# A change to a kernel

A Trainium2 kernel in raw Bass. Each change is traced through the code before it is run; then its result is given, and at the end why.

## The inputs

From the reference program:

~~~python
kernel_name = 'mk_decoder_preln_d1_seqx_r8_5ca915'
~~~

The reference program's inputs, by name, type and shape:

~~~text
x: float32 [8, 256, 128]
ctx_1024: float32 [8, 256, 128]
L0_attn_latent_queries: float32 [1, 64, 16, 8]
L0_attn_W_k: float32 [128, 128]
L0_attn_W_v: float32 [128, 128]
L0_attn_W_g: float32 [1024, 128]
L0_attn_W_p: float32 [128, 128]
L0_xattn_igate_kernel: float32 [384, 4]
L0_xattn_igate_bias: float32 [4]
L0_xattn_fgate_kernel: float32 [384, 4]
L0_xattn_fgate_bias: float32 [4]
L0_xattn_rms_scale: float32 [32]
L0_ffn_gate_w: float32 [8, 128]
L0_ffn_we_gate: float32 [8, 128, 128]
L0_ffn_we_up: float32 [8, 128, 128]
L0_ffn_we_down: float32 [8, 128, 128]
L0_ffn_ws_gate: float32 [256, 128]
L0_ffn_ws_up: float32 [256, 128]
L0_ffn_ws_down: float32 [128, 256]
~~~

## The kernel

This version passes the check below. Parts that the changes do not touch are left out, as marked.

~~~python
from contextlib import ExitStack
import numpy as np
import concourse.bass as bass
from concourse import mybir
ALU = mybir.AluOpType
ACT = mybir.ActivationFunctionType
AX_X = mybir.AxisListType.X
F32 = mybir.dt.float32
BF16 = mybir.dt.bfloat16
U32 = mybir.dt.uint32
F32R = mybir.dt.float32r
B, T, C = 8, 256, 128
P = 128
TT = T // P
NT = B * TT
H, L, D = 16, 64, 8
HP = H // 2
NH, HD = 4, 32
BH = B * NH
E, I = 8, 128
NSH = 2
CAP = 640
BLK = 4
NB = NT // BLK
WV = 2 * D + 1
VCOLS = HP * TT * WV
LN_EPS = 1e-5
RMS_EPS = 1e-6
ATTN_DVE_STEPS = 15
MIX_DVE_STEPS = 8
NEG = -1.0e30
WARM = 16
def constants():
# ... lines 34 to 39 left out
    return {
# ... lines 41 to 43 left out
        "latent_mask": np.tile(latent, (1, 8)).astype(np.float32),
        "causal_mask": np.where(i[:, None] <= i[None, :], 0.0, NEG).astype(np.float32),
        "before": (i[:, None] < i[None, :]).astype(np.float32),
        "expert_ids": np.tile(np.repeat(np.arange(E), NT)[None, :], (P, 1)).astype(np.float32),
    }
class Chain:
    def __init__(self, eng, sem):
        self.eng, self.sem, self.total, self.base, self.k = eng, sem, 0, 0, 0
    def loop(self, t, per):
        self.total += self.k
        self.base, self.per, self.k = self.total + t * per, per, 0
    def end(self, n):
        assert self.k == self.per, f"steps in the loop: {self.k}"
        self.total += n * self.per
        self.base, self.k = self.total, 0
    def count(self, ins):
        self.k += 1
        ins.then_inc(self.sem, 1)
    def wait(self):
        self.eng.wait_ge(self.sem, self.base + self.k)
    def step(self, ins):
        self.count(ins)
        self.wait()
def decoder_layer(nc, a, out):
    scale = 1.0 / float(np.sqrt(D))
    qk_scale = 1.0 / float(np.sqrt(HD))
    with ExitStack() as ctx:
        def sb(name, shape, dt=F32):
            return ctx.enter_context(nc.sbuf_tensor(name, shape, dt))
        def pb(name, shape):
            return ctx.enter_context(nc.psum_tensor(name, shape, F32))
        def sem(name):
            return ctx.enter_context(nc.semaphore(name))
# ... lines 77 to 96 left out
        before, before_b = sb("before_s", [P, P]), sb("before_b", [P, P], BF16)
# ... lines 98 to 106 left out
        ve1, ve2, ve3 = (sb(f"ve{i}", [P, TT]) for i in (1, 2, 3))
        rs1, rs2, rs3 = (sb(f"rs{i}", [P, TT]) for i in (1, 2, 3))
        nb1, nb2, nb3 = (sb(f"nb{i}", [P, TT]) for i in (1, 2, 3))
        xn1, xn2, xn3 = (sb(f"xn{i}", [P, TT, C]) for i in (1, 2, 3))
        xnT, xkT = sb("xnT", [C, T]), sb("xkT", [C, P])
        xn_hi, xn_lo = sb("xn_hi", [C, T], F32R), sb("xn_lo", [C, T], F32R)
# ... lines 113 to 151 left out
        ps3, ps4 = pb("ps3", [P, 512]), pb("ps4", [P, 512])
# ... lines 153 to 164 left out
        var1_v, var2_v, var3_v = sem("var1_v"), sem("var2_v"), sem("var3_v")
        rs1_p, rs2_p, rs3_p = sem("rs1_p"), sem("rs2_p"), sem("rs3_p")
        xn1_a, xn2_a, xn3_a = sem("xn1_a"), sem("xn2_a"), sem("xn3_a")
        kT_v, v_a, gsub_v, ssub_v, at_v, lat_v, wn_v, x1_v = (sem(n) for n in ("kT_v", "v_a", "gsub_v", "ssub_v", "at_v", "lat_v", "wn_v", "x1_v"))
        kkv_v, gt_mm, gT_a, gates_mm, gr_a, flog_a, m_v, em_a, emT_mm, emT_a, cs_v, gi_p, giT_mm, giT_a, neg_v, dif_p = (
            sem(n) for n in ("kkv_v", "gt_mm", "gT_a", "gates_mm", "gr_a", "flog_a", "m_v", "em_a", "emT_mm", "emT_a", "cs_v", "gi_p", "giT_mm", "giT_a", "neg_v", "dif_p"))
        d_mm, qk_mm, d_a, c_v, pv_mm, hs_a, ht_mm = (sem(n) for n in ("d_mm", "qk_mm", "d_a", "c_v", "pv_mm", "hs_a", "ht_mm"))
        var4_v, y_v, y2_p, x2_p, x3_mm, x3_a = (
            sem(n) for n in ("var4_v", "y_v", "y2_p", "x2_p", "x3_mm", "x3_a"))
# ... lines 174 to 192 left out
        GROUPS = (range(0, B - 2), range(B - 2, B))
# ... lines 194 to 217 left out
        def _(pool):
# ... lines 219 to 235 left out
            def scale_bias(var_ready, b, mv, ve, rs, nb, applied, done):
                pool.wait_ge(var_ready, b + 1)
                if isinstance(b, int) and b > 0:
                    pool.wait_ge(applied, b)
                own.count(pool.tensor_tensor(nb, mv[:, :, 0], minus[:], ALU.mult))
                own.step(pool.tensor_tensor(ve, mv[:, :, 1], ln_eps[:], ALU.add))
                own.step(pool.tensor_tensor(rs, ve, mhalf[:, 0:TT], ALU.pow))
                pool.tensor_tensor(nb, nb, rs, ALU.mult).then_inc(done, 1)
            mh4 = mhalf[:].rearrange("p (n h) -> p n h", n=TT)
            def low_part(b):
                pool.wait_ge(xnT_a, b + 1)
                pool.tensor_tensor(xn_lo[:], xnT[:], xn_hi[:].bitcast(F32), ALU.subtract).then_inc(xnlo_p, 1)
            def attn_step(t, front=True, nxt=True, tail=True):
                if front:
                    low_part(t + 1)
                if nxt:
                    scale_bias(var1_v, t + 2, mv1, ve1[:], rs1[:], nb1[:], xn1_a, rs1_p)
                if tail:
                    scale_bias(var2_v, t - 1, mv2, ve2[:], rs2[:], nb2[:], xn2_a, rs2_p)
            scale_bias(var1_v, 0, mv1, ve1[:], rs1[:], nb1[:], xn1_a, rs1_p)
            low_part(0)
# ... lines 257 to 270 left out
            def key_rows(i):
                pool.wait_ge(cs_v, i + 1)
                if i:
                    pool.wait_ge(giT_mm, i)
                pool.tensor_tensor(gi[:], gr[i][0:BH, :], cs[:], ALU.subtract).then_inc(gi_p, 1)
                pool.wait_ge(gi_p, i + 1)
                own.step(pool.tensor_tensor(dif[:], gi[:, P:T], gi[:, 0:P], ALU.subtract))
                own.step(pool.tensor_copy(dif3[i][0:BH, :], dif[:]))
                own.step(pool.tensor_tensor(dif_r[:], dif[:], dif3[i][0:BH, :], ALU.subtract))
            def key_low(i):
                own.step(pool.tensor_copy(dif_b[:], dif_r[:]))
                own.step(pool.tensor_copy(dif3[i][BH:2 * BH, :], dif_b[:]))
                pool.tensor_tensor(dif3[i][2 * BH:3 * BH, :], dif_r[:], dif_b[:], ALU.subtract).then_inc(dif_p, 1)
                pool.wait_ge(dif_p, i + 1)
# ... lines 285 to 288 left out
            def mix_step(t):
                b = t - 2
                if 0 <= b < B:
                    pool.wait_ge(var4_v, b + 1)
                    own.step(pool.tensor_tensor(ve4[:], v4[:], rms_eps[:], ALU.add))
                    own.step(pool.tensor_tensor(rs4[:], ve4[:], mh4, ALU.pow))
                    pool.wait_ge(y_v, b + 1)
                    pool.tensor_tensor(y2.rearrange("p n (h d) -> p (n h) d", h=NH), y1[:].rearrange("p n (h d) -> p (n h) d", h=NH),
                                       rs4[:].rearrange("p n h -> p (n h)").unsqueeze(2).to_broadcast([P, TT * NH, HD]),
                                       ALU.mult).then_inc(y2_p, 1)
                    pool.wait_ge(y2_p, b + 1)
                    pool.tensor_tensor(x[:, tiles(b), :], x[:, tiles(b), :], y2, ALU.add).then_inc(x2_p, 1)
                if 0 <= t - 3 < B:
                    scale_bias(var3_v, t - 3, mv3[(t - 3) % 2], ve3[:], rs3[:], nb3[:], xn3_a, rs3_p)
            for t in range(B + 3):
                mix_step(t)
# ... lines 305 to 308 left out
            def sum_experts(k, first, experts=E):
                for e in range(1, experts):
                    pool.wait_ge(yw_v, k * E + e + 1)
                    if e > 1:
                        pool.wait_ge(acc_p, k * (E - 1) + e - 1)
                    elif not first:
                        pool.wait_ge(fin_v, k)
                    pool.tensor_tensor(acc[:], acc[:] if e > 1 else yw[0][:], yw[e % 2][:], ALU.add).then_inc(acc_p, 1)
# ... lines 317 to 321 left out
        def _(act):
# ... lines 323 to 327 left out
            def copy_gates(b):
                act.wait_ge(gt_mm, b + 1)
                if isinstance(b, int) and b >= GROUPS[1][0]:
                    act.wait_ge(gates_mm, 1)
                act.copy(gT[:].rearrange("p n (g b h) -> p (n g) b h", g=2, b=B)[:, :, bass.ds(b, 1), :],
                         gates_ps.rearrange("p (a o h) -> p a o h", o=1, h=NH)).then_inc(gT_a, 1)
            def gate_rows(i):
                act.wait_ge(gates_mm, i + 1)
                act.wait_ge(rows_ld, 16 * len(rows_loads))
                act.activation(gr[i][:], group_rows, ACT.Identity, bias=gate_bias[:]).then_inc(gr_a, 1)
            def log_parts(i):
                f = slice(BH, 2 * BH)
                act.wait_ge(gr_a, i + 1)
                own.step(act.activation(f_abs[f, :], gr[i][f, :], ACT.Abs))
                own.step(act.activation(f_exp[f, :], f_abs[f, :], ACT.Exp, scale=-1.0))
                act.activation(f_log[f, :], f_exp[f, :], ACT.Ln, bias=1.0).then_inc(flog_a, 1)
            def exp_m(i):
                act.wait_ge(m_v, i + 1)
                if i:
                    act.wait_ge(emT_mm, i)
                act.activation(em[:], m_row[:], ACT.Exp, scale=-1.0).then_inc(em_a, 1)
            def exp_gates(b, n, first):
                act.wait_ge(gsub_v, 2 * b + n + 1)
                if not first:
                    act.wait_ge(et_mm, 2 * b + n - 1)
                act.activation(g_exp[:, n, :], g_sub[:, n, :], ACT.Exp, scale=scale).then_inc(ge_a, 1)
            def copy_xnT(b):
                act.wait_ge(xn_mm, b + 1)
                act.copy(xkT[:].rearrange("c (n t) -> c n t", n=TT), ps3[:, 0:T].rearrange("c (n t) -> c n t", n=TT)[:, :, 0:L])
                act.copy(xn_hi[:], ps3[:, 0:T])
                act.copy(xnT[:], ps3[:, 0:T]).then_inc(xnT_a, 1)
            def normalise(t, rs, nb, xn, ready, done):
                act.wait_ge(ready, t + 1)
                for n in range(TT):
                    ins = act.activation(xn[:, n, :], x[:, t * TT + n, :], ACT.Identity, bias=nb[:, n:n + 1], scale=rs[:, n:n + 1])
                ins.then_inc(done, 1)
            normalise(0, rs1, nb1, xn1, rs1_p, xn1_a)
            copy_xnT(0)
            act.wait_ge(zero_p, 1)
            def copy_qT(b):
                act.wait_ge(q_mm, b + 1)
                act.copy(qT[:, toks(b)], ps3[:, T:2 * T]).then_inc(qT_a, 1)
            def step(t, front=True, nxt=True, tail=True, q=True):
                if front:
                    act.wait_ge(kT_v, t + 1)
                    if tail:
                        act.wait_ge(at_mm, t)
                    vps = ps3[:, 2 * P:3 * P].rearrange("q (p j) -> q p j", p=HP)
                    va = vaug[:, 0:HP * TT * WV].rearrange("q (p n j) -> q p n j", p=HP, n=TT)
                    act.copy(va[0:64, :, 0, 0:2 * D], vps[0:64])
                    act.copy(va[64:128, :, 1, 0:2 * D], vps[64:128]).then_inc(v_a, 1)
                if q:
                    normalise(t - 2, rs2, nb2, xn2, rs2_p, xn2_a)
                if nxt:
                    normalise(t + 1, rs1, nb1, xn1, rs1_p, xn1_a)
                if front and not tail:
                    exp_gates(t, 0, True)
                if front:
                    act.wait_ge(ssub_v, t + 1)
                    if tail:
                        act.wait_ge(pt_mm, t)
                    act.activation(prob[:], s_sub[:], ACT.Exp, scale=scale).then_inc(p_a, 1)
                if tail:
                    act.wait_ge(wt_mm, t)
                    act.copy(wu[:].rearrange("p g t -> p (g t)"), ps4[:]).then_inc(wu_a, 1)
                if q:
                    copy_qT(t - 2)
                if front and tail:
                    exp_gates(t, 0, False)
                if q:
                    copy_gates(t - 2)
                def copy_pT():
                    act.wait_ge(pt_mm, t + 1)
                    if tail:
                        act.wait_ge(at_mm, t)
                    act.copy(pT[:], ps1[:]).then_inc(pT_a, 1)
                def copy_wnT():
                    act.wait_ge(wn_mm, t)
                    act.copy(wnT[:], ps4[:, 0:T]).then_inc(wnT_a, 1)
                def copy_eT(n, ps):
                    act.wait_ge(et_mm, 2 * t + n + 1)
                    act.copy(eT[:, :, n * P:(n + 1) * P], ps[:].rearrange("p (h t) -> p h t", h=HP)).then_inc(eT_a, 1)
                gates_first = not tail
                if nxt:
                    act.wait_ge(g_mm, 2 * t + 2)
                    copy_xnT(t + 1)
                elif front:
                    copy_pT()
                    gate_rows(0)
                    copy_wnT()
                    log_parts(0)
                    exp_gates(t, 1, False)
                if front:
                    if tail:
                        act.wait_ge(wt_mm, t)
                    if gates_first:
                        copy_eT(0, ps0)
                    if nxt:
                        copy_pT()
                    if not gates_first:
                        copy_eT(0, ps0)
                if tail and nxt:
                    copy_wnT()
                if front:
                    if nxt:
                        exp_gates(t, 1, not tail)
                    copy_eT(1, ps2)
            step(0, tail=False, q=False)
            step(1, q=False)
            with act.Fori(2, B - 1) as t:
                step(t)
            step(B - 1, nxt=False)
            def copy_xT(b):
                act.wait_ge(x3_mm, b + 1)
                act.copy(xT[:, toks(b)], ps3[:, 0:T])
                act.copy(x_hi[:, toks(b)], ps3[:, 0:T]).then_inc(x3_a, 1)
            def copy_q_last(b):
                act.wait_ge(q_mm, b + 1)
                act.copy(qT[:, toks(b)], ps3[:, T:2 * T]).then_inc(qT_a, 1)
            def decays(b, h):
                act.wait_ge(d_mm, NH * b + h + 1)
                if b:
                    act.wait_ge(c_v, NH * (b - 1) + h + 1)
                act.wait_ge(giT_a, group_of(b) + 1)
                act.activation(decay[:, h, :], halves(ps0, h)[:, 0:T + P], ACT.Exp, bias=giT[:, NH * b + h:NH * b + h + 1]).then_inc(d_a, 1)
            group_cols = lambda i: slice(NH * GROUPS[i][0], NH * GROUPS[i][-1] + NH)
            def copy_gi(i):
                act.wait_ge(giT_mm, i + 1)
                act.copy(giT[:, group_cols(i)], ps3[:, 2 * T - BH:2 * T][:, group_cols(i)]).then_inc(giT_a, 1)
            def copy_em(i):
                act.wait_ge(emT_mm, i + 1)
                act.copy(emT[:, :, group_cols(i)],
                         ps3[:, T:T + TT * BH].rearrange("p (n r) -> p n r", n=TT)[:, :, group_cols(i)]).then_inc(emT_a, 1)
            def evacuate(b):
                act.wait_ge(pv_mm, b + 1)
                if b:
                    act.wait_ge(ht_mm, b)
                act.activation(hs[:], ps3[:, 0:T], ACT.Identity, scale=rms_c[:])
                act.activation(sqT, ps3[:, 0:T], ACT.Square)
                act.copy(ss, ps3[:, T:2 * T]).then_inc(hs_a, 1)
            def mix_step(t, after=None):
                if 1 <= t <= 2:
                    copy_gates(B - 3 + t)
                if t < B:
                    decays(t, 2)
                    decays(t, 3)
                if t == 2:
                    gate_rows(1)
                if t >= 4:
                    normalise(t - 4, rs3, nb3, xn3, rs3_p, xn3_a)
                if 1 <= t <= B:
                    evacuate(t - 1)
                if t == 2:
                    log_parts(1)
                if t + 1 < B:
                    decays(t + 1, 0)
                    decays(t + 1, 1)
                if after:
                    after()
                if t == 1:
                    copy_q_last(B - 1)
                if t == 4:
                    exp_m(1)
                if t >= 4:
                    copy_xT(t - 4)
                if t == 4:
                    copy_gi(1)
                    copy_em(1)
            exp_m(0)
            copy_gi(0)
            decays(0, 0)
            decays(0, 1)
            act.wait_ge(wt_mm, B)
            act.copy(wu[:].rearrange("p g t -> p (g t)"), ps4[:]).then_inc(wu_a, 1)
            decays(0, 2)
            decays(0, 3)
            normalise(B - 2, rs2, nb2, xn2, rs2_p, xn2_a)
            act.wait_ge(wn_mm, B)
            act.copy(wnT[:], ps4[:, 0:T]).then_inc(wnT_a, 1)
            copy_em(0)
            decays(1, 0)
            decays(1, 1)
            copy_q_last(B - 2)
            normalise(B - 1, rs2, nb2, xn2, rs2_p, xn2_a)
            def silu(n, par):
                act.wait_ge(gu_mm, n + 1)
                if not (isinstance(n, int) and n < 2):
                    act.wait_ge(hh_v, n - 1)
                act.activation(si[par][:], halves(ps0, par), ACT.Silu).then_inc(si_a, 1)
            for t in range(1, B - 1):
                mix_step(t)
            mix_step(B - 1, after=lambda: silu(0, 0))
            mix_step(B, after=lambda: silu(1, 1))
            normalise(B - 3, rs3, nb3, xn3, rs3_p, xn3_a)
            silu(2, 0)
            copy_xT(B - 3)
            silu(3, 1)
            silu(4, 0)
            normalise(B - 2, rs3, nb3, xn3, rs3_p, xn3_a)
            copy_xT(B - 2)
            normalise(B - 1, rs3, nb3, xn3, rs3_p, xn3_a)
            silu(5, 1)
            copy_xT(B - 1)
            act.wait_ge(lsub_v, 1)
            act.activation(lexp, lsub, ACT.Exp).then_inc(lexp_a, 1)
            for n in range(6, NSH * NB):
                silu(n, n % 2)
            with act.Fori(0, NB) as k:
                for e in range(E):
                    silu(routed(k, e), e % 2)
        @block.vector
        def _(dve):
            own = Chain(dve, dve_own)
            tt = dve.tensor_tensor
            def stats(b, bn):
                for n in range(TT):
                    own.count(dve.bn_stats(bn[:, n, :], x[:, b * TT + n, :]))
            def moments(bn, mv, done):
                for n in range(TT):
                    ins = dve.bn_aggr(mv[:, n, :], bn[:, n, :])
                    if n < TT - 1:
                        own.count(ins)
                ins.then_inc(done, 1)
            dve.wait_ge(x0_ld, 16)
            stats(0, bn1)
            own.wait()
            moments(bn1, mv1, var1_v)
            for j in range(2):
                half = slice(512 * j, 512 * j + 512)
                if j == 0:
                    dve.wait_ge(wg_ld, 16)
                dve.tensor_copy(wg_hi[:, half], wg[:, half]).then_inc(wghi_v, 1)
            for j in range(2):
                half = slice(512 * j, 512 * j + 512)
                dve.wait_ge(wghi_v, j + 1)
                tt(wg_lo[:, half], wg[:, half], wg_hi[:, half].bitcast(F32), ALU.subtract).then_inc(wglo_v, 1)
            dve.wait_ge(ident_ld, 16)
            own.step(dve.tensor_copy(ident_b[:], ident[:]))
            eye = ident[:].rearrange("p (h l) -> p h l", h=2)
            own.step(tt(rep_b[:].rearrange("p (h l) -> p h l", h=2), eye[:, 0:1, :].to_broadcast([P, 2, L]),
                        eye[:, 1:2, :].to_broadcast([P, 2, L]), ALU.add))
            dve.wait_ge(mask_ld, 16 * len(mask_loads))
            own.step(dve.tensor_copy(latent_mask_b[:], latent_mask[:]))
            own.step(dve.tensor_copy(causal_b[:], causal[:]))
            own.step(dve.tensor_copy(before_b[:], before[:]))
            dve.tensor_copy(pick_h[:], ident[:].rearrange("p (h d) -> p h d", h=NH)[:, :, 0]).then_inc(const_v, 1)
            dve.tensor_reduce(ones_h[:], ident[:].rearrange("p (h d) -> p h d", h=NH), AX_X, ALU.add).then_inc(const_v, 1)
            for part in range(3):
                dve.tensor_copy(pick[BH * part:BH * part + BH], ident[0:BH, 0:BH]).then_inc(const_v, 1)
            def subtract_max(ps, n_groups, mx, dst, ready, count, used, used_count, done):
                dve.wait_ge(ready, count)
                if used is not None:
                    dve.wait_ge(used, used_count)
                v = ps[:].rearrange("p (g l) -> p g l", g=n_groups)
                own.step(dve.tensor_reduce(mx, v, AX_X, ALU.max))
                tt(dst.rearrange("p (g l) -> p g l", g=n_groups), v, mx.unsqueeze(2).to_broadcast([P, n_groups, L]),
                   ALU.subtract).then_inc(done, 1)
            def keys(b, nxt=True):
                if nxt:
                    stats(b + 1, bn1)
                dve.wait_ge(kv_mm, b + 1)
                if not (isinstance(b, int) and b == 0):
                    dve.wait_ge(s_mm, b)
                own.step(tt(k1[:], ps3[:, 0:P], cos[:], ALU.mult))
                own.step(tt(k2[:], ps3[:, P:2 * P], sin[:], ALU.mult))
                tt(kT[:], k1[:], k2[:], ALU.add).then_inc(kT_v, 1)
                if nxt:
                    moments(bn1, mv1, var1_v)
            def weights(t):
                dve.wait_ge(wtr_mm, t)
                w = ps4[:].rearrange("p (g j) -> p g j", j=32)
                own.step(dve.reciprocal(w_rden[:].rearrange("p (g h) -> p g h", h=2), w[:, :, 2 * D:2 * D + 2]))
                tt(wn[:].rearrange("p n (g h d) -> p (n g) h d", h=2, d=D),
                   w[:, :, 0:2 * D].rearrange("p g (h d) -> p g h d", h=2),
                   w_rden[:].rearrange("p (g h) -> p g h", h=2).unsqueeze(3).to_broadcast([P, TT * HP, 2, D]),
                   ALU.mult).then_inc(wn_v, 1)
            def attn_residual(t):
                dve.wait_ge(pr_mm, t)
                tt(x[:, tiles(t - 1), :], x[:, tiles(t - 1), :], ps4[:, 0:T].rearrange("p (n c) -> p n c", n=TT),
                   ALU.add).then_inc(x1_v, 1)
                dve.wait_ge(x1_v, t)
            def step(t, front=True, nxt=2, tail=True, rows=None):
                first = not tail
                if front:
                    if first:
                        subtract_max(ps0, H, g_max[:, 0, :], g_sub[:, 0, :], g_mm, 2 * t + 1,
                                     None if first else ge_a, 2 * t - 1, gsub_v)
                    subtract_max(ps1, 16, s_max[:], s_sub[:], s_mm, t + 1, None if first else p_a, t, ssub_v)
                    if not first:
                        subtract_max(ps0, H, g_max[:, 0, :], g_sub[:, 0, :], g_mm, 2 * t + 1,
                                     None if first else ge_a, 2 * t - 1, gsub_v)
                if tail:
                    weights(t)
                if front:
                    subtract_max(ps2, H, g_max[:, 1, :], g_sub[:, 1, :], g_mm, 2 * t + 2,
                                 None if first else ge_a, 2 * t, gsub_v)
                if nxt:
                    keys(t + 1, nxt=nxt == 2)
                if front:
                    dve.wait_ge(at_mm, t + 1)
                    av = ps1[:].rearrange("q (p w) -> q p w", p=HP)
                    den = av[:, :, 0:TT * WV].rearrange("q p (n j) -> q p n j", n=TT)[:, :, :, 2 * D]
                    own.step(dve.reciprocal(a_rden[:], den))
                    for h2 in range(2):
                        r = slice(64 * h2, 64 * h2 + 64)
                        chunks = av[r, :, 0:TT * WV].rearrange("q p (n j) -> q p n j", n=TT)
                        ins = tt(a_n[r], chunks[:, :, :, D * h2:D * h2 + D], a_rden[r].unsqueeze(3).to_broadcast([64, HP, TT, D]), ALU.mult)
                        if h2 < 1:
                            own.count(ins)
                    ins.then_inc(at_v, 1)
                if tail and not rows:
                    attn_residual(t)
                if front:
                    own.wait()
# ... lines 642 to 644 left out
                    own.count(tt(lat[0:64, :, 0:D], a_n[0:64, :, 0, :], a_n[0:64, :, 1, :], ALU.add))
                if tail and not rows:
                    stats(t - 1, bn2)
                    own.wait()
# ... lines 649 to 658 left out
            def scan_rows(i):
                dve.wait_ge(flog_a, i + 1)
                own.step(dve.scalar_tensor_tensor(out=logf[:], in0=gr[i][f, :], scalar=0.0, in1=f_log[f, :],
                                                  op0=ALU.min, op1=ALU.subtract))
                if i:
                    dve.wait_ge(gi_p, i)
                dve.tensor_tensor_scan(cs[:], logf[:], zeros[:], 0.0, ALU.add, ALU.add).then_inc(cs_v, 1)
                if i:
                    dve.wait_ge(em_a, i)
                dve.tensor_tensor_scan(m_row[:], logf[:], gr[i][0:BH, :], -3.0e38, ALU.add, ALU.max).then_inc(m_v, 1)
            def neg_rows(i):
                dve.wait_ge(m_v, i + 1)
                own.step(tt(neg[:], cs[:], m_row[:], ALU.subtract))
                own.step(dve.tensor_copy(neg3[i][0:BH, 0:T], neg[:]))
                own.step(tt(neg_r[:], neg[:], neg3[i][0:BH, 0:T], ALU.subtract))
            def neg_low(i):
                own.step(dve.tensor_copy(neg3[i][BH:2 * BH, 0:T], neg_r[:]))
                own.step(tt(neg3[i][2 * BH:3 * BH, 0:T], neg_r[:], neg3[i][BH:2 * BH, 0:T], ALU.subtract))
                dve.tensor_copy(neg3[i][:, T:T + P], neg3[i][:, P:T]).then_inc(neg_v, 1)
# ... lines 678 to 694 left out
            def low_part(b):
                dve.wait_ge(x3_a, b + 1)
                tt(x_lo[:, toks(b)], xT[:, toks(b)], x_hi[:, toks(b)].bitcast(F32), ALU.subtract).then_inc(xlo_v, 1)
            def weigh(b, h):
                dve.wait_ge(qk_mm, b + 1)
                dve.wait_ge(d_a, NH * b + h + 1)
                if b > 1 and h == 0:
                    dve.wait_ge(pv_mm, b - 1)
                dve.scalar_tensor_tensor(out=cc[b % 2][:, h, :], in0=score_bank(h)[:, 0:T + P], scalar=qk_scale,
                                         in1=decay[:, h, :], op0=ALU.mult, op1=ALU.mult).then_inc(c_v, 1)
# ... lines 705 to 719 left out
            def mixed_moments(b):
                dve.wait_ge(x2_p, b + 1)
                stats(b, bn3)
                own.wait()
                if b > 1:
                    dve.wait_ge(rs3_p, b - 1)
                moments(bn3, mv3[b % 2], var3_v)
            def mix_step(t):
                if t < B:
                    for h in range(NH):
                        weigh(t, h)
                if t >= 5:
                    low_part(t - 5)
                if 1 <= t <= B:
                    normaliser(t - 1)
                if t >= 2:
                    mixed_moments(t - 2)
                if t == 2:
                    scan_rows(1)
                if t == 3:
                    neg_rows(1)
                if t == 4:
                    neg_low(1)
# ... lines 743 to 755 left out
            def hidden(n, slot):
                dve.wait_ge(si_a, n + 1)
                if not (isinstance(n, int) and n < 4):
                    dve.wait_ge(dn_mm, n - 3)
                tt(hh[slot], halves(ps1, slot), si[slot % 2], ALU.mult).then_inc(hh_v, 1)
            def add_shared(k):
                dve.wait_ge(dn_mm, NSH * (k + 1))
                dve.wait_ge(xn3_a, min(B, (k + 1) * BLK // TT))
                xb = x[:, k * BLK:(k + 1) * BLK, :]
                tt(xb, xb, halves(ps2, 1).rearrange("p (n c) -> p n c", n=BLK), ALU.add).then_inc(sx_v, 1)
# ... lines 766 to 819 left out
            def places():
                dve.wait_ge(cnt_mm, 1)
                flat = lambda v: v.rearrange("p e n -> p (e n)")
                own.step(dve.tensor_copy(flat(tot), ps4[:, 3 * P:4 * P]))
                own.step(dve.tensor_tensor_scan(flat(pre), flat(carry[:]), flat(tot), 0.0, ALU.mult, ALU.add))
                own.step(tt(flat(pre), flat(pre), flat(tot), ALU.subtract))
                own.step(tt(flat(pos), ps4[:, 2 * P:3 * P], flat(pre), ALU.add))
                dve.scalar_tensor_tensor(out=comb, in0=pos, scalar=float(CAP), in1=ow,
                                         op0=ALU.is_lt, op1=ALU.mult).then_inc(comb_v, 1)
                dve.wait_ge(sx_v, NB)
                dve.wait_ge(comb_v, 1)
            def weighted(k, e, first=False):
                dve.wait_ge(dn_mm, routed(k, e) + 1)
                if not first or e >= 2:
                    dve.wait_ge(acc_p, k * (E - 1) + max(e - 2, 1) if e >= 2 else k * (E - 1))
                tt(yw[e % 2], halves(ps2, e).rearrange("p (n c) -> p n c", n=BLK),
                   comb[:, e, bass.ds(k * BLK, BLK)].unsqueeze(2).to_broadcast([P, BLK, C]), ALU.mult).then_inc(yw_v, 1)
            def finish(k):
                xb = x[:, bass.ds(k * BLK, BLK), :]
                dve.wait_ge(acc_p, (k + 1) * (E - 1))
                tt(xb, xb, acc, ALU.add).then_inc(fin_v, 1)
            def experts(k, first):
                for e in range(0, E, 2):
                    if e or not first:
                        hidden(routed(k, e), e % 4)
                        hidden(routed(k, e + 1), e % 4 + 1)
# ... lines 846 to 850 left out
                    if e:
                        weighted(k, e - 2, first)
                        weighted(k, e - 1, first)
                    elif not first:
                        weighted(k - 1, E - 2)
                        weighted(k - 1, E - 1)
# ... lines 857 to 869 left out
        def _(pe):
            mm = pe.matmul
            def gates_of(b):
                pe.wait_ge(rows_ld, 16 * len(rows_loads))
                pe.wait_ge(kkv_v, 1)
                pe.wait_ge(qT_a, b + 1)
                for n in range(TT):
                    cols = bass.ds(b * T + n * P, P)
                    out_n = gates_ps[:, 2 * NH * n:2 * NH * n + 2 * NH].rearrange("p (g h) -> p g h", g=2)
                    mm(out_n, ctxT[:, cols], gate_cols(kk), start=True, stop=False)
                    ins = mm(out_n, qT[:, cols], gate_cols(kq), start=False, stop=True)
                ins.then_inc(gt_mm, 1)
            def gate_rows(i):
                pe.wait_ge(gT_a, GROUPS[i][-1] + 2)
                for n in range(TT):
                    ins = pe.transpose(ps3[0:2 * BH, n * P:n * P + P], gT[:, n, :], ident[:])
                ins.then_inc(gates_mm, 1)
            def transpose_em(i):
                pe.wait_ge(em_a, i + 1)
                for n in range(TT):
                    ins = pe.transpose(ps3[:, T + n * BH:T + (n + 1) * BH], em[:, n * P:(n + 1) * P], ident[0:BH, 0:BH])
                ins.then_inc(emT_mm, 1)
            def transpose_gi(i):
                pe.wait_ge(gi_p, i + 1)
                pe.transpose(ps3[:, 2 * T - BH:2 * T], gi[:, 0:P], ident[0:BH, 0:BH]).then_inc(giT_mm, 1)
            def transpose_xn(b):
                pe.wait_ge(xn1_a, b + 1)
                for n in range(TT):
                    ins = pe.transpose(ps3[:, n * P:(n + 1) * P], xn1[:, n, :], ident[:])
                ins.then_inc(xn_mm, 1)
# ... lines 900 to 905 left out
            def keys_values(b):
                pe.wait_ge(xnT_a, b + 1)
                mm(ps3[:, 0:P], wk[:], xkT[:], start=True, stop=True)
                mm(ps3[:, P:2 * P], wkr[:], xkT[:], start=True, stop=True)
                mm(ps3[:, 2 * P:3 * P], xkT[:], wv[:], start=True, stop=True).then_inc(kv_mm, 1)
            keys_values(0)
            pe.wait_ge(wglo_v, 2)
            def heads(t, later):
                pe.wait_ge(eT_a, 2 * t)
                pe.wait_ge(lat_v, t)
                if later:
                    pe.wait_ge(x1_v, t - 1)
                for p in range(HP):
                    r = 32 * (p % 4)
                    ins = mm(ps4[r:r + 32, T * (p // 4):T * (p // 4) + T], lat[:, p, :], eT[:, p, :],
                             start=True, stop=True)
                ins.then_inc(wt_mm, 1)
            def transpose_heads(t):
                pe.wait_ge(wu_a, t)
                for n in range(TT):
                    for g in range(2):
                        ins = pe.transpose(ps4[:, (2 * n + g) * P:(2 * n + g + 1) * P], wu[:, g, n * P:(n + 1) * P], ident[:])
                ins.then_inc(wtr_mm, 1)
            def transpose_wn(t):
                pe.wait_ge(wn_v, t)
                for n in range(TT):
                    ins = pe.transpose(ps4[:, n * P:(n + 1) * P], wn[:, n, :], ident[:])
                ins.then_inc(wn_mm, 1)
            def project(t):
                pe.wait_ge(wnT_a, t)
                for n in range(TT):
                    ins = mm(ps4[:, n * P:(n + 1) * P], wnT[:, n * P:(n + 1) * P], wp[:], start=True, stop=True)
                ins.then_inc(pr_mm, 1)
            def transpose_xn2(b):
                pe.wait_ge(xn2_a, b + 1)
                pe.wait_ge(gT_a, b + 1)
                for n in range(TT):
                    ins = pe.transpose(ps3[:, T + n * P:T + n * P + P], xn2[:, n, :], ident[:])
                ins.then_inc(q_mm, 1)
            def step(t, front=True, nxt=True, tail=True, q=True):
                first = not tail
                def gates(n, ps):
                    if not first:
                        pe.wait_ge(eT_a, 2 * t - 1 + n)
                    for j in range(2):
                        for i, (xp, wp_) in enumerate(((xn_hi, wg_hi), (xn_hi, wg_lo), (xn_lo, wg_hi))):
                            ins = mm(ps[:, 512 * j:512 * j + 512], xp[:, n * P:(n + 1) * P], wp_[:, 512 * j:512 * j + 512],
                                     start=(i == 0), stop=(i == 2))
                    ins.then_inc(g_mm, 1)
                if front and first:
                    pe.wait_ge(xnlo_p, t + 1)
                    gates(0, ps0)
                if front:
                    pe.wait_ge(kT_v, t + 1)
                    if first:
                        pe.wait_ge(const_v, 5)
                        pe.wait_ge(zero_p, 1)
                        pe.wait_ge(attn_ld, 16 * len(attn_loads))
                    if not first:
                        pe.wait_ge(at_v, t)
                    sides = [(ps1[:, 512 * i:512 * i + 512], slice(64 * i, 64 * i + 64)) for i in range(2)]
# ... lines 967 to 972 left out
                    ins.then_inc(s_mm, 1)
                if front and not first:
                    pe.wait_ge(xnlo_p, t + 1)
                    gates(0, ps0)
                if tail:
                    heads(t, q)
                if q:
                    pe.wait_ge(v_a, t + 1)
                    transpose_xn2(t - 2)
                if front:
                    gates(1, ps2)
                if tail:
                    transpose_heads(t)
                if q and not nxt:
                    gates_of(t - 2)
                if nxt:
                    if q:
                        pe.wait_ge(qT_a, t - 1)
                    else:
                        pe.wait_ge(v_a, t + 1)
                    transpose_xn(t + 1)
                if q and nxt:
                    gates_of(t - 2)
                def transpose_gates(n, ps):
                    pe.wait_ge(ge_a, 2 * t + n + 1)
                    for p in range(HP):
                        ins = pe.transpose(ps[:, p * P:(p + 1) * P], g_exp[:, n, p * P:(p + 1) * P], ident[:])
                    ins.then_inc(et_mm, 1)
                gates_first = first
                if front:
                    if gates_first:
                        transpose_gates(0, ps0)
                    pe.wait_ge(p_a, t + 1)
                    for p in range(HP):
                        ins = pe.transpose(ps1[:, p * P:(p + 1) * P], prob[:, p * P:(p + 1) * P], ident[:])
                    ins.then_inc(pt_mm, 1)
                    if not nxt:
                        gate_rows(0)
                    if not gates_first:
                        transpose_gates(0, ps0)
                if tail:
                    transpose_wn(t)
                if nxt:
                    keys_values(t + 1)
                if front:
                    pe.wait_ge(pT_a, t + 1)
                    for p in range(HP):
                        w = p * TT * WV
                        ins = mm(ps1[:, p * P:p * P + TT * WV], pT[:, p * P:(p + 1) * P], vaug[:, w:w + TT * WV], start=True, stop=True)
                    ins.then_inc(at_mm, 1)
                if tail:
                    project(t)
                if front:
                    transpose_gates(1, ps2)
            step(0, tail=False, q=False)
            step(1, q=False)
            for t in range(2, B - 1):
                step(t)
            step(B - 1, nxt=False)
            def decay_logs(b, h):
                if b or h > 1:
                    pe.wait_ge(d_a, NH * b + h - 1)
                g, r, d = group_of(b), pick[:, NH * b + h:NH * b + h + 1].to_broadcast([3 * BH, P]), halves(ps0, h)
                if b == GROUPS[g][0] and h == 0:
                    pe.wait_ge(neg_v, g + 1)
                    pe.wait_ge(dif_p, g + 1)
                mm(d[:, 0:T + P], r, neg3[g][:], start=True, stop=True)
                mm(d[:, T:T + P], dif3[g][:], r, start=False, stop=True, skip_group_check=True)
                corners = d[:, 0:T + P].rearrange("p (n t) -> p n t", t=P)[:, 0:TT + 1:TT, :]
                mm(corners, ident_b[:], causal_b[:].unsqueeze(1).to_broadcast([P, TT, P]), start=False, stop=True,
                   skip_group_check=True).then_inc(d_mm, 1)
            def scores(b):
                if b:
                    pe.wait_ge(c_v, NH * b)
                for n in range(TT):
                    for h in range(NH):
                        rows = slice(HD * h, HD * h + HD)
                        cols = slice(0, T) if n == 0 else slice(T, T + P)
                        ins = mm(score_bank(h)[:, cols], ctxT[rows, b * T + n * P:b * T + n * P + P], qT[rows, b * T + n * P:(b + 1) * T],
                                 start=(n == 0), stop=True, skip_group_check=True)
                ins.then_inc(qk_mm, 1)
            def weigh_values(b):
                pe.wait_ge(c_v, NH * (b + 1))
                if b == 0:
                    pe.wait_ge(val_ld, 16)
                    pe.wait_ge(gT_a, B)
                elif b == 1:
                    pe.wait_ge(gr_a, 2)
                elif b == 4:
                    pe.wait_ge(emT_a, 2)
                elif b > 4:
                    pe.wait_ge(x3_a, b - 3)
                for src, col in ((vall, 0), (None, T)):
                    for n in range(TT):
                        for h in range(NH):
                            rows = slice(HD * h, HD * h + HD)
                            w = ones_f[:] if src is None else src[:, b * TT + n, rows]
                            m_ = cc[b % 2][:, h, 0:T] if n == 0 else cc[b % 2][:, h, T:T + P]
                            ins = mm(ps3[rows, col + n * P:col + T], w, m_, start=(n == 0 and col == 0), stop=True, skip_group_check=True)
                ins.then_inc(pv_mm, 1)
            def transpose_mixed(b):
                pe.wait_ge(hs_a, b + 1)
                if b == 0:
                    pe.wait_ge(x1_v, B)
                else:
                    pe.wait_ge(y_v, b)
                if b >= 4:
                    pe.wait_ge(x3_a, b - 3)
                    logits(b - 4)
                for n in range(TT):
                    pe.transpose(ps4[:, n * P:(n + 1) * P], hs[:, n * P:(n + 1) * P], ident[:])
                for i, (src, sel) in enumerate(((ss, pick_h), (sqT, ones_h))):
                    for n in range(TT):
                        o = T + (i * TT + n) * NH
                        ins = mm(ps4[:, o:o + NH], src[:, n * P:(n + 1) * P], sel[:], start=True, stop=True, skip_group_check=True)
                ins.then_inc(ht_mm, 1)
            def logits(b):
                if b == 0:
                    pe.wait_ge(exp_ld, 16 * len(exp_loads))
                for n in range(b * TT, b * TT + TT):
                    ins = mm(ps4[:, 3 * P + n * E:3 * P + n * E + E], xT[:, n * P:(n + 1) * P], gate_w[:, 0:E],
                             start=True, stop=True, skip_group_check=True)
                return ins
            def transpose_xn3(b):
                pe.wait_ge(xn3_a, b + 1)
                pe.wait_ge(hs_a, min(B, b + 4))
                if b:
                    pe.wait_ge(x3_a, b)
                for n in range(TT):
                    ins = pe.transpose(ps3[:, n * P:(n + 1) * P], xn3[:, n, :], ident[:])
                ins.then_inc(x3_mm, 1)
            def mix_step(t, after=None):
                if t < B:
                    scores(t)
                    if 1 <= t <= 2:
                        gates_of(B - 3 + t)
                    decay_logs(t, 2)
                    decay_logs(t, 3)
                if t == 2:
                    gate_rows(1)
                    decay_logs(t + 1, 0)
                    decay_logs(t + 1, 1)
                if 1 <= t <= B:
                    weigh_values(t - 1)
                if t != 2 and t + 1 < B:
                    decay_logs(t + 1, 0)
                    decay_logs(t + 1, 1)
                if after:
                    after()
                if 1 <= t <= B:
                    transpose_mixed(t - 1)
                if t == 1:
                    transpose_xn2(B - 1)
                if t == 4:
                    transpose_gi(1)
                    transpose_em(1)
                if t >= 4:
                    transpose_xn3(t - 4)
            transpose_gi(0)
            pe.wait_ge(eT_a, 2 * B - 1)
            decay_logs(0, 0)
            decay_logs(0, 1)
            heads(B, True)
            pe.wait_ge(at_v, B)
            pe.wait_ge(eT_a, 2 * B)
            scores(0)
            pe.wait_ge(giT_a, 1)
            transpose_em(0)
            transpose_heads(B)
            decay_logs(0, 2)
            decay_logs(0, 3)
            transpose_wn(B)
            decay_logs(1, 0)
            decay_logs(1, 1)
            project(B)
            pe.wait_ge(emT_a, 1)
            transpose_xn2(B - 2)
            for t in range(1, B - 1):
                mix_step(t)
            def up(n, e, k):
                par = e % 2
                if not (isinstance(n, int) and n < 2):
                    pe.wait_ge(si_a, n - 1)
                    pe.wait_ge(hh_v, n - 1)
                xh, xl = (v[:, bass.ds(k * BLK * P, BLK * P)] for v in (x_hi, x_lo))
                for ps, (hi, lo) in zip((ps0, ps1), we_parts):
                    for i, (w, cols) in enumerate(((hi, xh), (hi, xl), (lo, xh))):
                        ins = mm(halves(ps, par), w[:, e, :], cols, start=(i == 0), stop=(i == 2))
                ins.then_inc(gu_mm, 1)
            def down(n, e, slot, ps, add=False):
                pe.wait_ge(hh_v, n + 1)
                for m in range(BLK):
                    ins = mm(ps[:, m * P:(m + 1) * P], hh[slot][:, m * P:(m + 1) * P], we_d[:, e, :],
                             start=(m == 0 and not add), stop=True, skip_group_check=True)
                ins.then_inc(dn_mm, 1)
            def shared_down(k, js=range(NSH)):
                if k and js[0] == 0:
                    pe.wait_ge(sx_v, k)
                for j in js:
                    down(NSH * k + j, E + j, (NSH * k + j) % 4, halves(ps2, 1), add=j > 0)
            pe.wait_ge(exp_ld, 16 * len(exp_loads))
            pe.wait_ge(we_p, 2)
            def first_up():
                pe.wait_ge(xlo_v, BLK // TT)
                pe.wait_ge(c_v, NH * B - 3)
                pe.wait_ge(d_a, NH * B - 1)
                up(0, E, 0)
            def second_up():
                pe.wait_ge(d_a, NH * B)
                up(1, E + 1, 0)
            mix_step(B - 1, after=first_up)
            mix_step(B, after=second_up)
            pe.wait_ge(xlo_v, 2 * BLK // TT)
            up(2, E, 1)
            shared_down(0)
            transpose_xn3(B - 3)
            pe.wait_ge(y_v, B)
            logits(B - 4)
            up(3, E + 1, 1)
            pe.wait_ge(xlo_v, 3 * BLK // TT)
            up(4, E, 2)
            shared_down(1)
            transpose_xn3(B - 2)
            logits(B - 3)
            up(5, E + 1, 2)
            transpose_xn3(B - 1)
            logits(B - 2)
            shared_down(2, [0])
            pe.wait_ge(x3_a, B)
            logits(B - 1).then_inc(lg_mm, 1)
            pe.wait_ge(xlo_v, B)
            up(6, E, 3)
            shared_down(2, [1])
            up(7, E + 1, 3)
            up(routed(0, 0), 0, 0)
            shared_down(NB - 1)
            def count_before():
                pe.wait_ge(ohb_v, 1)
                ohf = ohb[:].rearrange("p e n -> p (e n)")
                mm(ps4[:, 2 * P:3 * P], before_b[:], ohf, start=True, stop=True)
                mm(ps4[:, 3 * P:4 * P], ones_b[:], ohf, start=True, stop=True).then_inc(cnt_mm, 1)
            def routed_down(k, e, first=False):
                if not first or e >= 2:
                    pe.wait_ge(yw_v, k * E + e - 1)
                elif e == 1:
                    pe.wait_ge(sx_v, NB)
                down(routed(k, e), e, e % 4, halves(ps2, e))
            def experts(k, first):
                for e in range(0, E, 2):
                    if e or not first:
                        up(routed(k, e), e, k)
                    up(routed(k, e + 1), e + 1, k)
                    if first and e == 2:
                        count_before()
                    if e:
                        routed_down(k, e - 2, first)
                        routed_down(k, e - 1, first)
                    elif not first:
                        routed_down(k - 1, E - 2)
                        routed_down(k - 1, E - 1)
            experts(0, True)
            with pe.Fori(1, NB) as k:
                experts(k, False)
            routed_down(NB - 1, E - 2)
            routed_down(NB - 1, E - 1)
def kernel(x, ctx_1024, L0_attn_latent_queries, L0_attn_W_k, L0_attn_W_v, L0_attn_W_g, L0_attn_W_p,
           L0_xattn_igate_kernel, L0_xattn_igate_bias, L0_xattn_fgate_kernel, L0_xattn_fgate_bias,
           L0_xattn_rms_scale, L0_ffn_gate_w, L0_ffn_we_gate, L0_ffn_we_up, L0_ffn_we_down,
           L0_ffn_ws_gate, L0_ffn_ws_up, L0_ffn_ws_down):
    import concourse.bacc as bacc
    from concourse.bass_utils import run_bass_kernel_spmd
    con = np.ascontiguousarray
    latents = np.asarray(L0_attn_latent_queries)[0]
    qblk = np.zeros((H, D, HP, 2, L), np.float32)
    for h in range(H):
        qblk[h, :, h // 2, h % 2, :] = latents[:, h, :].T
    wkT = np.asarray(L0_attn_W_k).T
    swap = np.arange(C) ^ 1
    ik, fk = np.asarray(L0_xattn_igate_kernel), np.asarray(L0_xattn_fgate_kernel)
    def gate_kernel(part):
        g = np.zeros((C, B, 2, B, NH), np.float32)
        for b in range(B):
            g[:, b, 0, b, :] = ik[part * C:(part + 1) * C]
            g[:, b, 1, b, :] = fk[part * C:(part + 1) * C]
        return g.reshape(C, B, 2 * BH)
    gate_w = np.zeros((C, 96), np.float32)
    gate_w[:, 0:E] = np.asarray(L0_ffn_gate_w).T
    def experts(routed, shared, down):
        r, s = np.asarray(routed), np.asarray(shared)
        s = s.reshape(C, NSH, I).transpose(1, 0, 2) if down else s.reshape(NSH, I, C)
        return con(np.concatenate([r, s]).transpose(2, 0, 1))
    arrays = {
# ... lines 1265 to 1269 left out
        "gate_bias": con(np.concatenate([np.tile(L0_xattn_igate_bias, B), np.tile(L0_xattn_fgate_bias, B)])[:, None]),
        "rms": con(np.broadcast_to(np.tile(L0_xattn_rms_scale, NH), (P, TT, C))),
# ... lines 1272 to 1278 left out
    ins = {n: nc.dram_tensor(f"in_{n}", v.shape, mybir.dt.from_np(v.dtype), kind="ExternalInput").ap() for n, v in arrays.items()}
    out = nc.dram_tensor("out", (B, T, C), F32, kind="ExternalOutput").ap()
# ... lines 1281 to 1284 left out
~~~

## The check

Each version is built for the chip and then run in the instruction-level simulator with its race detector on. The run must end, and the outputs must be finite and agree with the reference within bounds. A version can fail by a data race, a semaphore race, a deadlock, NaN or inf, wrong values, a read of memory that it has not written, or a refusal by the build. The simulator fills memory that was never written with NaN and refuses most reads of bytes that still belong to an earlier tile.

## Change 1, to the kernel above

~~~diff
--- before.py
+++ after.py
@@ -468,31 +468,35 @@
             def mix_step(t, after=None):
                 if 1 <= t <= 2:
                     copy_gates(B - 3 + t)
+                if t == 1:
+                    normalise(B - 1, rs2, nb2, xn2, rs2_p, xn2_a)
+                if t >= 3:
+                    evacuate(t - 1)
                 if t < B:
                     decays(t, 2)
                     decays(t, 3)
                 if t == 2:
                     gate_rows(1)
-                if t >= 4:
-                    normalise(t - 4, rs3, nb3, xn3, rs3_p, xn3_a)
-                if 1 <= t <= B:
+                if t < 3:
                     evacuate(t - 1)
                 if t == 2:
                     log_parts(1)
-                if t + 1 < B:
-                    decays(t + 1, 0)
-                    decays(t + 1, 1)
-                if after:
-                    after()
-                if t == 1:
-                    copy_q_last(B - 1)
-                if t == 4:
-                    exp_m(1)
                 if t >= 4:
                     copy_xT(t - 4)
                 if t == 4:
                     copy_gi(1)
                     copy_em(1)
+                if t + 1 < B:
+                    decays(t + 1, 0)
+                    decays(t + 1, 1)
+                if 3 <= t < B:
+                    normalise(t - 3, rs3, nb3, xn3, rs3_p, xn3_a)
+                if after:
+                    after()
+                if t == 1:
+                    copy_q_last(B - 1)
+                if t == 3:
+                    exp_m(1)
             exp_m(0)
             copy_gi(0)
             decays(0, 0)
@@ -508,7 +512,6 @@
             decays(1, 0)
             decays(1, 1)
             copy_q_last(B - 2)
-            normalise(B - 1, rs2, nb2, xn2, rs2_p, xn2_a)
             def silu(n, par):
                 act.wait_ge(gu_mm, n + 1)
                 if not (isinstance(n, int) and n < 2):
@@ -1102,32 +1105,38 @@
                     ins = pe.transpose(ps3[:, n * P:(n + 1) * P], xn3[:, n, :], ident[:])
                 ins.then_inc(x3_mm, 1)
             def mix_step(t, after=None):
+                if t >= 3:
+                    weigh_values(t - 1)
                 if t < B:
                     scores(t)
-                    if 1 <= t <= 2:
+                    if t < 3:
                         gates_of(B - 3 + t)
                     decay_logs(t, 2)
                     decay_logs(t, 3)
                 if t == 2:
                     gate_rows(1)
                     decay_logs(t + 1, 0)
+                if t < 3:
+                    weigh_values(t - 1)
+                    if t == 1:
+                        decay_logs(t + 1, 0)
                     decay_logs(t + 1, 1)
-                if 1 <= t <= B:
-                    weigh_values(t - 1)
-                if t != 2 and t + 1 < B:
+                if t == 4:
+                    pe.wait_ge(hs_a, t)
+                    transpose_gi(1)
+                    transpose_em(1)
+                if t >= 4:
+                    transpose_xn3(t - 4)
+                if t < 3 or not after:
+                    transpose_mixed(t - 1)
+                if 3 <= t < B - 1:
                     decay_logs(t + 1, 0)
                     decay_logs(t + 1, 1)
                 if after:
                     after()
-                if 1 <= t <= B:
                     transpose_mixed(t - 1)
                 if t == 1:
                     transpose_xn2(B - 1)
-                if t == 4:
-                    transpose_gi(1)
-                    transpose_em(1)
-                if t >= 4:
-                    transpose_xn3(t - 4)
             transpose_gi(0)
             pe.wait_ge(eT_a, 2 * B - 1)
             decay_logs(0, 0)
~~~

### Trace

1. The diff, hunk by hunk.
 - Act `mix_step`, top: `normalise(B - 1, rs2, ...)` enters at t=1 (reads x, rs2, nb2, writes xn2, raises xn2_a). `evacuate(t - 1)` moves to the front for t>=3 (reads ps3, writes hs, sqT, ss).
 - Act, middle: `copy_xT`, `copy_gi(1)`, `copy_em(1)` (ps3) move before `decays(t+1, *)`. `normalise(t-4)` at t>=4 becomes `normalise(t-3)` for 3<=t<B (xn3, rs3_p, xn3_a). `exp_m(1)` goes from t=4 to t=3.
 - Act prologue: `normalise(B - 1, rs2, ...)` is removed.
 - PE `mix_step`: `weigh_values(t-1)` (ps3) comes first for t>=3. At t=2 it falls between `decay_logs(3,0)` and `decay_logs(3,1)`. The gi/em transposes and `transpose_xn3` (ps3) move before `transpose_mixed` (ps4), with an extra `pe.wait_ge(hs_a, t)` at t=4. `after()` precedes `transpose_mixed` at t=7 and 8.

2. Call counts. PE decay_logs(t+1,*): t=1 through the `t < 3` branch, t=2 through the `t == 2` branch for h=0 and the `t < 3` branch for h=1, t=3..6 through `3 <= t < B - 1`; b=2..7 are each covered once for h=0 and 1. `transpose_mixed`: t=1..6 have no `after` and call it once; t=7 and 8 skip the first call and make the second. Act normalise on rs3: t=3..7 gives 0..4, and 5, 6, 7 follow the loop. `exp_m(1)` and `normalise(7, rs2)` each occur once. No count drifts.

3. Moved `normalise(7)` on xn2. Is xn2 still being read by `transpose_xn2(6)`? `copy_q_last(B - 2)` runs earlier on Act and waits q_mm>=7, raised by that transpose. The new predecessor `copy_gates(6)` waits gt_mm>=7, from `gates_of(6)`: that needs qT_a>=7 (copy_q_last(6)) and, before it, `scores(1)` with c_v>=4. c_v 4 needs d_a 4 and scores(0), both before this point. xn2_a 8 is consumed by `transpose_xn2(7)` at the end of PE step 1. Nothing printed that leads to gt_mm 7 waits for xn2_a 8, so no cycle forms.

4. Steps 1 and 2. gT_a has a base increment in left-out lines: `gate_rows(1)` waits 9 with eight copies. PE step 1: `weigh_values(0)` waits gT_a>=8, met by copy_gates(6), as before. Act evacuate(0), then decays(2,0) needs d_mm 9, issued right after weigh_values(0). PE step 2: decay_logs(3,0) waits d_a>=11, meaning decays(2,2), whose d_mm 11 is already issued. `weigh_values(1)` waits gr_a>=2, raised by Act `gate_rows(1)` after decays(2,3); that needs d_mm 12 and gates_mm 2, both issued earlier. decay_logs(3,1) then waits d_a>=12. All progress.

5. Step 3. PE weigh_values(2) waits only c_v>=12. Can it overwrite ps3 while evacuate(1) reads it? PE's preceding `transpose_mixed(1)` waited `hs_a` >= 2, raised by the last ps3 read of evacuate(1); ScalarE is strict FIFO. That closes both the overwrite and the bank collision. c_v 12 needs d_a 12 and qk_mm 3, both from step 2. Act evacuate(2) waits pv_mm 3 and ht_mm 2, so hs, sqT and ss are free.

6. Act `normalise(0)` at t=3 waits rs3_p>=1. Pool step 3 first does b=1: y_v>=2, from DVE normaliser(1), which depends on ht_mm 2 in PE step 2. Then scale_bias(0) needs var3_v 1, from DVE step 2. None depends on later Act work. x tiles 0 and 1 are final by x2_p 1, which precedes var3_v 1. `exp_m(1)` waits m_v>=2 (DVE scan_rows(1) at t=2, after flog_a 2 in Act step 2) and emT_mm>=1, so em is safely overwritten.

7. Step 4, the ps3 sequence. PE: weigh_values(3), scores(4), decay_logs(4,2), (4,3), `pe.wait_ge(hs_a, t)` with 4, then gi, em, xn3. Does evacuate(3) race with the gi transpose into columns 448:512? hs_a 4 says it finished. Act evacuate(3) waits pv_mm 4 and ht_mm 3, both earlier. transpose_em(1) waits em_a>=2, now raised at the end of Act step 3. transpose_xn3(0) waits xn3_a>=1, also step 3. Act copy_xT(0) waits x3_mm 1, after all three writes, so ACT reads and PE writes on ps3 do not overlap.

8. Cycle through gi_p? `transpose_gi(1)` now precedes `transpose_mixed(3)`, so key_rows(1) on Pool must not need y_v 4. Its call site is in left-out lines after `mix_step(t)` in the Pool loop. Printed code bounds it: Pool mix_step(5) calls scale_bias(2), which waits xn3_a>=2. In the earlier version Act raised that only after copy_gi(1) in step 4, itself waiting on gi_p 2. A passing kernel therefore has key_rows(1) by the end of Pool step 4. Pool step 4 needs y_v 3 (ht_mm 3, PE step 3), var3_v 2 (DVE step 3) and xn3_a 1 (Act step 3). All exist before the new wait, so the cycle does not close.

9. Step 5. weigh_values(4) waits emT_a>=2; copy_em(1) is issued after copy_xT(0) and copy_gi(1) on Act, so ps3 is free. decay_logs(6,0) waits neg_v 2 and dif_p 2, still after transpose_mixed(4). decays(6,0) waits giT_a>=2, from Act step 4.

10. Middle trip t=6. PE: weigh_values(5) waits c_v 24 and x3_a 2 (copy_xT(1), Act step 5); transpose_xn3(2) waits xn3_a 3 (Act step 5), hs_a 6, x3_a 2. Act: evacuate(5), decays(6,2), (6,3), copy_xT(2), decays(7,0), (7,1), normalise(3). decays(7,0) needs d_mm 29 after transpose_mixed(5), which waits y_v 5 from DVE step 5, and c_v 25 from weigh(6,0) with d_a 25, available from step 5. normalise(3) writes xn3 after copy_xT(2) waited x3_mm 3, so the transpose has read it. rs3_p 4 needs y_v 5 and var3_v 4, both from DVE step 5. DVE weigh(6,0) waits pv_mm 5, met.

11. Steps 7 and 8. PE 7: transpose_xn3(3), then first_up (xlo_v 2, c_v 29, d_a 31), then transpose_mixed(6). Act 7: normalise(4) needs rs3_p 5, from Pool step 7 with y_v 6 (transpose_mixed(5)), before silu(0,0); no dependence on transpose_mixed(6). PE 8: weigh_values(7) waits c_v 32 and x3_a 4 (copy_xT(3), Act 7); transpose_xn3(4) needs xn3_a 5, hs_a 8, x3_a 4. Act 8 evacuate(7) needs pv_mm 8 and ht_mm 7, met; copy_xT(4) follows, then silu(1,1) behind second_up. Act normalise(5) waits rs3_p 6, needing y_v 7 from ht_mm 7, and xn3 was read before x3_mm 5. `up(2)` waits xlo_v 4 and hh_v 1; the DVE placement of hidden(0) is left out, but its producers precede it.

12. Aliases. sqT, ss and y2 are views whose backing is left out. evacuate(0) still follows normalise(7) and precedes transpose_xn2(7), unchanged. xn3 is its own tensor, so writing it a step earlier meets no other tile visible here. logits(b-4) keeps its x3_a wait.

13. Weighing. No operand or shape is new. The riskiest change is the ps3 rotation at t=4, with gi, em and xn3 ahead of transpose_mixed; `pe.wait_ge(hs_a, t)` closes the race and the Pool bound of step 8 closes the cycle. The remaining risk is in left-out DVE and Pool placement. The forecast is a pass.

Verdict before the run: it passes the check (chance of passing: 88 in 100).

### Result

The version passed the check.

## Why change 1 passed

A near version failed with a data race:

~~~text
PsumBankConflict: PSUM bank conflict (core 0): PE WRITE(ps3) and the earlier Activation READ(ps3) both use PSUM bank 6, partitions 0-31, and nothing orders them: the earlier instruction is Activation instruction #199 and engine PE is only synchronized with Activation instructions through #193.
Prior Instruction I-887 : ACT TensorCopy out=[dt.float32@wu_set+256:[[512, 128], [1, 256]]] in=[dt.float32@ps3_set+256:[[512, 128], [1, 256]]]  update:S[hs_a]++1
[cut]
~~~

From that version to this one:

~~~diff
--- before.py
+++ after.py
@@ -1123,4 +1123,5 @@
                     decay_logs(t + 1, 1)
                 if t == 4:
+                    pe.wait_ge(hs_a, t)
                     transpose_gi(1)
                     transpose_em(1)
~~~

The place that could most easily break is PE `mix_step` at t=4. `transpose_gi(1)` and `transpose_em(1)` write ps3, and they now stand before `transpose_mixed(3)`. In the earlier kernel that call's `pe.wait_ge(hs_a, b + 1)`, value 4, came first, so evacuate(3) had finished reading ps3. After the move, `transpose_gi` waits only `gi_p` and `transpose_em` only `em_a`, whose second increment comes from `exp_m(1)` in Act step 3, before evacuate(3). `transpose_xn3(0)` also waits hs_a 4, but it comes after both.

The near version differs only by lacking `pe.wait_ge(hs_a, t)`. Its message names an Activation TensorCopy from `ps3_set+256` that updates `hs_a`: this is `act.copy(ss, ps3[:, T:2 * T])`. PE was synchronized with Activation only through #193, while the read is #199. The PE write is likely `transpose_gi(1)`, the first unguarded one; its instruction is not printed.

With the wait, hs_a 4 orders all three reads of evacuate(3) before the writes, since ScalarE is strict FIFO. The rule comes from the message and the Trainium skill's PSUM page: two engines must not touch one bank and quadrant unordered, whatever columns they use. For the other early ps3 write, `weigh_values(t-1)` at t>=3, the reads of evacuate(t-2) are covered by the preceding `transpose_mixed(t-2)`, which waited hs_a t-1; from t=5 the later reads of `copy_em(1)` and `copy_xT` are covered by its own waits on `emT_a` and `x3_a`.

On a chip. No chip run of this version is shown, and a pass in the simulator leaves that open.

The trace in hindsight. The forecast was right. Step 7 decided it: it asked whether evacuate(3) races with the gi transpose and closed it with hs_a 4. One number there is false: "columns 448:512". BH is 32, so `ps3[:, 2 * T - BH:2 * T]` is columns 480:512; the conclusion stands, as both ranges lie in the same bank. Step 9 is also wrong to say that decay_logs(6,0) is "still after transpose_mixed(4)": in the earlier kernel `decay_logs(t + 1, 0)` at t=5 stood before `transpose_mixed(t - 1)`, and this change moves it behind. Step 8 reasoned from left-out Pool placement of `key_rows(1)`, using the old kernel's pass to bound it; step 11 left the DVE placement of `hidden(0)` open, and step 12 the backing of ss. The pass settles that no deadlock or reported race arises there in the simulator. The message also shows that ss lies in `wu_set`.

To carry over. When PE writes to a PSUM bank are moved ahead of a call that held a wait, check whether that wait also ordered another engine's last read of the bank, and whether the first moved write still has it in front.
